# A change to a kernel

A Trainium2 kernel in raw Bass. Each change is traced through the code before it is run; then its result is given, and at the end why.

## The inputs

The reference program's inputs, by name, type and shape:

~~~text
x: float32 [32, 128, 128]
ctx_1024: float32 [32, 128, 128]
mask_1x1xSxS2_ik0: int32 [1, 1, 128, 128]
L0_attn_Wq: float32 [128, 128]
L0_attn_bq: float32 [128]
L0_attn_Wk: float32 [32, 128]
L0_attn_bk: float32 [32]
L0_attn_Wv: float32 [32, 128]
L0_attn_bv: float32 [32]
L0_attn_Wo: float32 [128, 128]
L0_attn_bo: float32 [128]
L0_xattn_w_q: float32 [128, 128]
L0_xattn_b_q: float32 [128]
L0_xattn_w_k: float32 [128, 128]
L0_xattn_b_k: float32 [128]
L0_xattn_w_v: float32 [128, 128]
L0_xattn_b_v: float32 [128]
L0_xattn_w_o: float32 [128, 128]
L0_xattn_b_o: float32 [128]
L0_ffn_sg_w: float32 [256, 128]
L0_ffn_su_w: float32 [256, 128]
L0_ffn_sd_w: float32 [128, 256]
L0_ffn_router_w: float32 [8, 128]
L0_ffn_routing_bias: float32 [8]
L0_ffn_wg: float32 [8, 256, 128]
L0_ffn_wu: float32 [8, 256, 128]
L0_ffn_wd: float32 [8, 128, 256]
L1_attn_Wq: float32 [1024, 128]
L1_attn_Wk: float32 [1024, 128]
L1_attn_Wv: float32 [1024, 128]
L1_attn_Wo: float32 [128, 1024]
L1_attn_rel_bias: float32 [32, 16]
L1_xattn_Wq: float32 [128, 128]
L1_xattn_bq: float32 [128]
L1_xattn_Wk: float32 [128, 128]
L1_xattn_bk: float32 [128]
L1_xattn_Wv: float32 [128, 128]
L1_xattn_bv: float32 [128]
L1_xattn_Wo: float32 [128, 128]
L1_xattn_bo: float32 [128]
L1_ffn_router_w: float32 [128, 8]
L1_ffn_w1: float32 [8, 128, 128]
L1_ffn_w2: float32 [8, 128, 128]
L1_ffn_shared_gate_up: float32 [128, 256]
L1_ffn_shared_down: float32 [128, 128]
L1_ffn_shared_gate_w: float32 [128, 1]
~~~

## The kernel

This version passes the check below. Parts that the changes do not touch are left out, as marked.

~~~python
from contextlib import ExitStack
from dataclasses import dataclass
from typing import Callable
import numpy as np
import concourse.bass as bass
from concourse import mybir
ALU = mybir.AluOpType
ACT = mybir.ActivationFunctionType
AX = mybir.AxisListType
F32 = mybir.dt.float32
F32R = mybir.dt.float32r
BF16 = mybir.dt.bfloat16
I32 = mybir.dt.int32
B, S, D = 32, 128, 128
H, HD = 16, 8
G = 2
NG = B // G
GT = G * S
RING = 4
# ... lines 20 to 23 left out
ROWS = sum(hi - lo for lo, hi in WINDOWS) * HD
HALVES = 2
HH = H // HALVES
BASE = 64
TILE, SLOT = 32, 16
SHIFT = 2
FA, SA, LA, MA, VA = 5, 4, 3, 3, 3
EPS = 1e-5
class At:
    STEPS = G * RING
    def __init__(self, reg, k):
        self.reg, self.k = reg, k
    def batch(self, mul, add=0):
        if self.reg is None:
            return self.k * mul + add
        return self.reg * (self.STEPS * mul) + (self.k * mul + add)
    def group(self, mul, add=0):
        if self.reg is None:
            return (self.k // G) * mul + add
        return self.reg * (self.STEPS // G * mul) + ((self.k // G) * mul + add)
    def turn(self, mul, add=0, ahead=0):
        k = (self.k + ahead) // self.STEPS + add
        return mul * k if self.reg is None else self.reg * mul + mul * k
    def pair(self, mul, ahead=0, add=0):
        k = (self.k // G + ahead) // 2 + add
        return mul * k if self.reg is None else self.reg * (self.STEPS // G // 2 * mul) + mul * k
    def has(self, lo, hi):
        return self.reg is not None or lo <= self.k <= hi
def need(engine, semaphore, value):
    if isinstance(value, int) and value <= 0:
        return
    engine.wait_ge(semaphore, value)
# ... lines 56 to 91 left out
def steps(engine, emit, first, loops, last):
    k = first
    for loop_from, loop_to in loops:
        for k in range(k, loop_from):
            emit(At(None, k))
        with engine.Fori(0, (loop_to - loop_from) // At.STEPS) as i:
            for k in range(loop_from, loop_from + At.STEPS):
                emit(At(i, k))
        k = loop_to
    for k in range(k, last + 1):
        emit(At(None, k))
def joined_steps(engine, lead, lead_emit, emit, first, loops, last, handed=None, ask=0):
# ... lines 104 to 125 left out
        self.lead = None
    def steps(self):
        return range(self.lead.first, self.lead.begun)
class Prepare:
    LATE = 2
    PIECES = 4
# ... lines 132 to 134 left out
        at = [n * i // self.PIECES for i in range(self.PIECES + 1)]
# ... lines 136 to 151 left out
        source, by_rel_dram, _ = self.by_rel
# ... lines 153 to 155 left out
        _, by_rel_dram, bias = self.by_rel
# ... lines 157 to 165 left out
        whole, hi, _ = self.split_pieces()[i]
# ... lines 167 to 172 left out
        staging, _, halves, total, factor = self.folds[i]
# ... lines 174 to 183 left out
    SLOTS = 8
    def __init__(self, nc, ctx):
        def sb(label, shape):
            return ctx.enter_context(nc.sbuf_tensor(label, shape, F32))
        self.stats = sb("norm_stats", [S, self.SLOTS, 6])
        self.moments = sb("norm_moments", [S, self.SLOTS, 2])
        self.var_eps = sb("norm_var_eps", [S, self.SLOTS])
# ... lines 191 to 201 left out
    def finish(self, nc, pool, slot, batch, n, var_ready, count, finished, step=None, moments=None, var_eps=None):
        ring, these, plain = slice(slot, slot + n), bass.ds(batch, n), slice(0, n)
        moments, var_eps = moments or self.moments, var_eps or self.var_eps
        if step in (None, 0):
            nc.gpsimd.tensor_tensor(var_eps[:, ring], moments[:, ring, 1], self.eps[:, plain], ALU.add).then_inc(var_ready, 1)
        if step in (None, 1):
            nc.gpsimd.tensor_tensor(self.mean[:, these], moments[:, ring, 0], self.one[:, plain], ALU.mult)
        if step in (None, 2):
            pool.wait_ge(var_ready, count)
            nc.gpsimd.tensor_tensor(self.rstd[:, these], var_eps[:, ring], self.minus_half[:, plain], ALU.pow).then_inc(finished, 1)
# ... lines 212 to 218 left out
class Opening:
    PIECES = (0, 4, 8, 16, 24, 32)
    def __init__(self, nc, sem, ctx, a, x_sb, norm, ident, identb, by_rel):
        def sb(label, shape, dt=F32):
            return ctx.enter_context(nc.sbuf_tensor(f"load_{label}", shape, dt))
        self.a, self.x_sb, self.norm, self.ident, self.identb, self.by_rel = a, x_sb, norm, ident, identb, by_rel
# ... lines 225 to 229 left out
        self.stats, self.moments, self.var_eps = sb("stats", [S, B, 6]), sb("moments", [S, B, 2]), sb("var_eps", [S, B])
        self.ident_step, self.stats_taken, self.moments_ready = sem("ident_step"), sem("stats_taken"), sem("moments_ready")
        self.var_ready, self.rstd_ready = sem("var_ready"), sem("rstd_ready")
# ... lines 233 to 241 left out
        part = slice(these.start, these.stop)
# ... lines 243 to 253 left out
        ident, ident_step = self.ident, self.ident_step
# ... lines 255 to 261 left out
    def finish(self, nc, pool, i):
        these = self.batches(i)
        pool.wait_ge(self.moments_ready, i + 1)
        self.norm.finish(nc, pool, these.start, these.start, len(these), self.var_ready, i + 1, self.rstd_ready, None, self.moments, self.var_eps)
# ... lines 266 to 287 left out
def head_attention(nc, sem, name, x_sb, norm, ident, identb, QK, layers, mask, scale, prepare, opening, make_lead, staging, make_follow, handed):
    with ExitStack() as ctx:
        tiles = ExitStack()
        def sb(label, shape, dt=F32):
            return tiles.enter_context(nc.sbuf_tensor(f"{name}_{label}", shape, dt))
        def psum(label, shape, dt=F32):
            return tiles.enter_context(nc.psum_tensor(f"{name}_{label}", shape, dt))
# ... lines 295 to 300 left out
        lead = None if make_lead is None else make_lead(tiles, ps_max, ps_exp, ps_pv, ps_out, ps_xv, ps_qk)
        NL = len(layers)
        NB_ALL, NG_ALL = NL * B, NL * NG
        kv_src = [source for _, source in layers]
        wq, wk, wv, wo = ([sb(f"w{c}{i}", [D, D]) for i in range(NL)] for c in "qkvo")
        bq, bk, bv = ([sb(f"b{c}{i}", [D, 1]) for i in range(NL)] for c in "qkv")
        bo = [sb(f"bo{i}", [S, D]) for i in range(NL)]
        xn = sb("xn", [S, G, D])
        xnT = [sb(f"xnT{p}", [D, GT]) for p in range(RING)]
# ... lines 310 to 338 left out
        moments_ready, var_ready, rstd_ready = sem("moments_ready"), sem("var_ready"), sem("rstd_ready")
# ... lines 340 to 343 left out
        xn_ready = sem("xn_ready")
# ... lines 345 to 347 left out
        qk_made = sem("qk_made")
        qk_ready = sem("qk_ready")
        v_made = sem("v_made")
        v_ready = sem("v_ready")
# ... lines 352 to 367 left out
        o_ready = sem("o_ready")
# ... lines 369 to 372 left out
        x_done = sem("x_done")
# ... lines 374 to 377 left out
        FIRST, LAST = -2 * FA - 1, NB_ALL + 2
        LOOPS = [(i * B + 4, i * B + (20 if NL > 1 else 12)) for i in range(NL)]
# ... lines 380 to 394 left out
        def slot(t, ahead=0):
# ... lines 396 to 417 left out
        def sp_program(sp):
# ... lines 419 to 435 left out
            def emit(t):
                if t.has(1 - MA, NB_ALL - MA):
                    p, j = (t.k + MA - 1) // G % RING, (t.k + MA - 1) % G
                    turned = shiftT[(t.k + MA - 1) % 2]
                    sp.wait_ge(shiftT_ready, t.batch(1, MA))
                    apart(sp, t, turns_sp)
                    for half in range(HALVES):
                        at = half * BASE + ROWS
# ... lines 444 to 652 left out
        def act_program(act):
# ... lines 654 to 662 left out
            def emit(t):
                now, nxt, prev = t.has(0, NB_ALL - 1), t.has(1 - MA, NB_ALL - MA), t.has(1, NB_ALL)
                front = t.k % 2 == 0 and t.has(-2 * FA, 2 * NG_ALL - 2 - 2 * FA)
# ... lines 666 to 733 left out
        def pe_program(pe):
# ... lines 735 to 783 left out
            def values(t, u):
# ... lines 785 to 790 left out
                for i, h in enumerate(heads):
                    at = half * HH + h
# ... lines 793 to 834 left out
            def turn_o(t):
                pe.wait_ge(o_ready, t.batch(1, 0))
                need(pe, x_done, t.batch(1, -1))
                nc.tensor.transpose(ps_out[:, 0, :], o_tok[:].rearrange("s h d -> s (h d)"), ident[:]).then_inc(oT_made, 1)
# ... lines 839 to 842 left out
            def emit(t):
                even = t.k % 2 == 0
                now, nxt, prev = t.has(0, NB_ALL - 1), t.has(1 - MA, NB_ALL - MA), t.has(1, NB_ALL)
                front = even and t.has(-2 * FA, 2 * NG_ALL - 2 - 2 * FA)
# ... lines 847 to 873 left out
                if t.reg is None:
                    if t.k == NB_ALL - 3:
                        pe.wait_ge(max_taken, UNITS * NB_ALL)
                        pe.wait_ge(v_ready, NG_ALL)
                    for j in FRONTS.get(t.k, ()):
                        follow.pe_front(pe, Turn(None, j))
            joined_steps(pe, lead, lead and lead.pe, emit, FIRST, LOOPS, LAST, handed)
# ... lines 881 to 887 left out
@dataclass
class Lead:
    pool: Callable
# ... lines 891 to 896 stand in the diff
    join: int
    begun: int
    rstd_ready: object
    qk_ready: object
    biased: object
    pT_ready: object
    v_ready: object
# ... lines 904 to 916 stand in the diff
    E = sb("E", [S, KVH, S])
    sums = sb("sums", [S, KVH])
    recip = sb("recip", [S, KVH])
# ... lines 920 to 927 left out
    ps_k, ps_q = bank_k, bank_q
    moments_ready, var_ready, rstd_ready, turns_pool = sem("moments_ready"), sem("var_ready"), sem("rstd_ready"), sem("turns_pool")
    xn_ready, xT_made, xT_ready = sem("xn_ready"), sem("xT_made"), sem("xT_ready")
    qk_made, qk_ready, v_made, v_ready = sem("qk_made"), sem("qk_ready"), sem("v_made"), sem("v_ready")
    scored, biased, max_ready, exp_done = sem("scored"), sem("biased"), sem("max_ready"), sem("exp_done")
    recip_ready, probs_ready = sem("recip_ready"), sem("probs_ready")
# ... lines 934 to 941 stand in the diff
        pool = nc.gpsimd
        if t.reg is None and t.k == FIRST:
            pool.sem_inc(rstd_ready, norm.SLOTS // G)
        if t.k % 2 == 1 and t.has(3, B + 1):
            pool.wait_ge(moments_ready, t.group(1, 0))
            apart(pool, t, turns_pool)
            norm.finish(nc, pool, (t.k - 3) % norm.SLOTS, t.group(G, -G), G, var_ready, t.group(1, 0), rstd_ready)
    dve = nc.vector
    def normalise(t):
        need(dve, xT_made, t.group(1, FG + 1))
        for j in range(G):
            last = norm.normalise(nc, xn[:, j, :], x_sb, t.group(G, (FG + 1) * G + j))
        last.then_inc(xn_ready, 1)
    def dve_step(t):
# ... lines 956 to 962 left out
        if t.has(-AHEAD, B - 1 - AHEAD):
            p = (t.k + AHEAD) % 2
            dve.wait_ge(scored, t.batch(1, AHEAD + 1))
            need(dve, exp_done, t.batch(1, AHEAD - 1))
            nc.vector.tensor_tensor(scores[p][:], ps_scores[:, :, 0:2 * S].rearrange("q r (j k) -> q r j k", j=2), bias[:], ALU.add).then_inc(biased, 1)
            dve.wait_ge(biased, t.batch(1, AHEAD + 1))
            nc.vector.tensor_reduce(neg_max[p][:], scores[p][:].rearrange("q r j k -> q (r j) k"), AX.X, ALU.max, negate=True).then_inc(max_ready, 1)
        if t.has(0, B - 1):
            dve.wait_ge(pv_done, t.batch(1, 1))
            need(dve, y_made, t.batch(1, 0))
            nc.vector.tensor_copy(oT[:], ps_o[:, 0:2, :]).then_inc(o_ready, 1)
        if not even and t.has(-2 * FG - 1, 2 * NG - 2 * FG - 3):
            normalise(t)
        if t.has(0, B - 1):
            dve.wait_ge(y_made, t.batch(1, 1))
            xb = row(x_sb, t.batch(1, 0))
            nc.vector.tensor_tensor(xb, ps_xy[:, GT:GT + D], xb, ALU.add).then_inc(x_done, 1)
        if t.has(1, B):
            dve.wait_ge(x_done, t.batch(1, 0))
            apart(dve, t, turns_dve)
            norm.take_stats(nc, x_sb, (t.k - 1) % norm.SLOTS, t.batch(1, -1)).then_inc(stats_taken, 1)
        if even and t.has(2, B):
            dve.wait_ge(stats_taken, t.batch(1, 0))
            apart(dve, t, turns_dve)
            dve.wait_ge(rstd_ready, t.group(1, 0))
            apart(dve, t, turns_dve)
            for j in range(G):
                last = norm.aggregate(nc, (t.k - 2 + j) % norm.SLOTS)
            last.then_inc(moments_ready, 1)
    act = nc.scalar
    def act_step(t):
        now = t.has(0, B - 1)
        front = t.k % 2 == 0 and t.has(-2 * FG, 2 * NG - 2 - 2 * FG)
        if now:
            act.wait_ge(pT_made, t.batch(1, 1))
            need(act, pv_done, t.batch(1, 0))
            nc.scalar.copy(probsT[:], ps_pT[:]).then_inc(pT_ready, 1)
        if front:
            act.wait_ge(xT_made, t.group(1, FG + 1))
            need(act, qk_made, t.group(2, 0))
            need(act, v_made, t.group(1, 0))
            nc.scalar.copy(xnT[par(t, 2 * FG)][:], ps_xy[:, 0:GT]).then_inc(xT_ready, 1)
        if t.has(-2, B - 3):
            act.wait_ge(max_ready, t.batch(1, 3))
            need(act, probs_ready, t.batch(1, 2))
            for s in range(KVH):
                last = nc.scalar.activation(E[:, s, :], scores[t.k % 2][:, s // 2, s % 2, :], ACT.Exp, bias=neg_max[t.k % 2][:, s:s + 1], accum_out=sums[:, s:s + 1])
            last.then_inc(exp_done, 1)
        if front:
            for i, (dst, src) in enumerate(((Q, ps_q), (K, ps_k))):
                act.wait_ge(qk_made, t.group(2, 2 * FG + i + 1))
                if i == 0:
                    need(act, scored, t.batch(1, 0))
                nc.scalar.copy(dst[par(t, 2 * FG)][:], src[:]).then_inc(qk_ready, 1)
        if t.k % 2 == 1 and t.has(-1, 2 * NG - 3):
            act.wait_ge(v_made, t.group(1, 2))
            need(act, pv_done, t.batch(1, -1))
            nc.scalar.copy(V[par(t, 1)][:], ps_v[:]).then_inc(v_ready, 1)
    pe = nc.tensor
    def pe_step(t):
        even = t.k % 2 == 0
        now = t.has(0, B - 1)
        front = even and t.has(-2 * FG, 2 * NG - 2 - 2 * FG)
        if now:
            pe.wait_ge(probs_ready, t.batch(1, 1))
            need(pe, pT_ready, t.batch(1, 0))
            for s in range(KVH):
                last = nc.tensor.transpose(ps_pT[:, s, :], probs[:, s, :], ident[:])
            last.then_inc(pT_made, 1)
        if t.has(-AHEAD, B - 1 - AHEAD):
            p, b = par(t, AHEAD), (t.k + AHEAD) % G
            pe.wait_ge(qk_ready, t.group(2, 2 * ((t.k % G + AHEAD) // G) + 2))
            need(pe, biased, t.batch(1, AHEAD))
            for r in range(2):
                rows = slice(r * WD, (r + 1) * WD)
                for j in range(2):
                    last = nc.tensor.matmul(ps_scores[:, r, j * S:(j + 1) * S], Q[p][rows, j, b * S:(b + 1) * S], K[p][rows, j, b * S:(b + 1) * S],
                                            start=True, stop=True)
            last.then_inc(scored, 1)
        if front:
            pe.wait_ge(xn_ready, t.group(1, FG + 1))
            need(pe, x_done, t.batch(1, 0))
            for b in range(G):
                last = nc.tensor.transpose(ps_xy[:, b * S:(b + 1) * S], xn[:, b, :], ident[:])
            last.then_inc(xT_made, 1)
        if now:
            p, b = par(t), t.k % G
            pe.wait_ge(pT_ready, t.batch(1, 1))
            pe.wait_ge(v_ready, t.group(1, 1))
            need(pe, o_ready, t.batch(1, 0))
            for j in range(2):
                for r in range(2):
                    h = 2 * j + r
                    last = nc.tensor.matmul(ps_o[r * WD:(r + 1) * WD, j, :], V[p][:, b, h * WD:(h + 1) * WD], probsT[:, 2 * r + j, :], start=True, stop=True)
            last.then_inc(pv_done, 1)
        if front:
            pe.wait_ge(xT_ready, t.group(1, FG + 1))
            need(pe, qk_ready, t.group(2, 2 * FG))
            for weight, dst in ((wq, ps_q), (wk, ps_k)):
                for j in range(2):
                    last = nc.tensor.matmul(dst[:, j, :], weight[:, j * 128:(j + 1) * 128], xnT[par(t, 2 * FG)][:], start=True, stop=True)
                last.then_inc(qk_made, 1)
        if not even and t.has(-1, 2 * NG - 3):
            pe.wait_ge(xT_ready, t.group(1, 2))
            need(pe, v_ready, t.group(1, 1))
            for b in range(G):
                last = nc.tensor.matmul(ps_v[:, b, :], xnT[par(t, 1)][:, b * S:(b + 1) * S], wv[:], start=True, stop=True)
            last.then_inc(v_made, 1)
        if now:
            pe.wait_ge(o_ready, t.batch(1, 1))
            need(pe, x_done, t.batch(1, 0))
# ... lines 1074 to 1080 stand in the diff
EXP = 8
SLOTS = 16
CHUNKS = (
    [(None, True)] * 2 + [(e, True) for e in range(EXP) for _ in range(2)],
    [(e, False) for e in range(EXP)] + [(EXP, True)],
)
class Turn(At):
    STEPS = 2
# ... lines 1089 to 1118 left out
def experts(nc, sem, name, x_sb, norm, ident, QK, w, small, matrices, layer, out, ctx, normed, over):
# ... lines 1120 to 1125 left out
    GATES = 2 if n_up == C else 3
    HB = 3 if n_up == C else 6
    LAG = HB // 3 + 2
    def sb(label, shape, dt=F32, stack=ctx):
        return stack.enter_context(nc.sbuf_tensor(f"{name}_{label}", shape, dt))
# ... lines 1131 to 1147 left out
    xn = [spare[0][:, p].rearrange("s (a d) -> s a d", a=MG) for p in range(2)]
    xnT = [spare[1][:, p] for p in range(2)]
# ... lines 1150 to 1154 left out
    xn_ready, xT_made, xnT_ready, xh_ready = sem("xn_ready"), sem("xT_made"), sem("xnT_ready"), sem("xh_ready")
# ... lines 1156 to 1158 left out
    def psum(label, shape):
        return ctx.enter_context(nc.psum_tensor(f"{name}_{label}", shape, F32))
    act_out = [sb(f"act_out{b}", [128, MT]) for b in range(HB)]
    shared_out = [sb(f"shared_out{b}", [128, MT]) for b in range(2)]
    hidden = [sb(f"hidden{b}", [128, MT]) for b in range(HB)]
# ... lines 1164 to 1167 left out
    ps_y = psum("ps_y", [D, 2, MT])
    ps_gate = psum("ps_gate", [128, GATES, MT])
    ps_up = psum("ps_up", [128, UPS, MT])
    ps_xT = ps_y
# ... lines 1172 to 1176 left out
    hi_ready, lo_dve, lo_pool = sem("hi_ready"), sem("lo_dve"), sem("lo_pool")
    down_done, y_copied, y_turned, x_added = sem("down_done"), sem("y_copied"), sem("y_turned"), sem("x_added")
    stats_taken, moments_ready = sem("stats_taken"), sem("moments_ready")
    var_ready, rstd_ready = sem("var_ready"), sem("rstd_ready")
# ... lines 1181 to 1183 left out
    AHEAD = GATES
    HEAD_ROWS = 2
    share_head, x_stored = sem("share_head"), sem("x_stored")
    FIRST, LAST, LOOP_FROM, LOOP_TO = -1, NMG + 1, 3, NMG - 1
    both = [c for c in range(C) if chunks[c][0] is not None and chunks[c][1]]
# ... lines 1189 to 1205 left out
    def wait_lo(engine, t, c, group=0):
# ... lines 1207 to 1580 left out
W = S
HALF_B = B // 2
# ... lines 1583 to 1585 left out
F = 256
def sparse_experts(nc, sem, name, x_sb, norm, ident, QK, w, small, matrices, ctx, normed, over, blank, ahead):
    def sb(label, shape, dt=F32, stack=ctx):
        return stack.enter_context(nc.sbuf_tensor(f"{name}_{label}", shape, dt))
    def psum(label, shape):
        return ctx.enter_context(nc.psum_tensor(f"{name}_{label}", shape, F32))
# ... lines 1592 to 1594 left out
    xnT = [sb(f"xnT{p}", [D, MT]) for p in range(2)]
# ... lines 1596 to 1603 left out
    before, ones = sb("before", [S, S], BF16), sb("ones", [S, S], BF16)
    above = tables[:, 0:COUNTS]
    earlier = tables[:, COUNTS:COUNTS + EXP * EXP].rearrange("s (e i) -> s e i", e=EXP)
    starts = tables[:, COUNTS + EXP * EXP:COUNTS + EXP * EXP + PER_HALF]
    spare = [q[:, 0].rearrange("r h t -> r (h t)").bitcast(F32).rearrange("r (p c) -> r p c", p=2) for q in QK]
    xn = [spare[g // 2][:, g % 2].rearrange("s (a d) -> s a d", a=MG) for g in range(NMG)]
# ... lines 1610 to 1621 left out
    hidden = [sb(f"hidden{p}", [S, F]) for p in range(3)]
    hT_hi = [sb(f"hT_hi{p}", [128, F], F32R) for p in range(3)]
    hT_lo = [sb(f"hT_lo{p}", [128, F], F32R) for p in range(3)]
    xs = [sb(f"xs{p}", [S, D]) for p in range(RING)]
    rh = [sb(f"rh{p}", [D, W], F32R) for p in range(3)]
    rl = [sb(f"rl{p}", [D, W], F32R) for p in range(3)]
# ... lines 1628 to 1630 left out
    stats, moments, var_eps = sb("stats", [S, B, 6]), sb("moments", [S, B, 2]), sb("var_eps", [S, B])
    xs_dram = [nc.dram_tensor(f"{name}_xs_dram{h}", (PER_HALF * W, D), F32).ap() for h in range(2)]
    y_dram = [nc.dram_tensor(f"{name}_y_dram{h}", (PER_HALF * W, D), F32).ap() for h in range(2)]
    ps_y0 = psum("ps_y0", [S, MT])
    ps_xT = psum("ps_xT", [D, 2, MT])
    ps_gu = psum("ps_gu", [S, 2, 2 * F])
    ps_hT = psum("ps_hT", [128, 2, MT])
    ps_y1 = psum("ps_y1", [S, MT])
    ps_y = [ps_y1, ps_y0]
    ps_logits = ps_y0[:].rearrange("s (b e) -> s b e", e=SLOTS)
    ps_where = [ps_xT[:, h, 0:(HALF_B + 1) * EXP].rearrange("s (b e) -> s b e", e=EXP) for h in range(2)]
    small_loaded, preset, blanked, cleared = sem("small_loaded"), sem("preset"), sem("blanked"), sem("cleared")
    xn_ready, xT_made, xnT_ready, xh_ready, xl_ready = sem("xn_ready"), sem("xT_made"), sem("xnT_ready"), sem("xh_ready"), sem("xl_ready")
    logits_made, route_step, squashed, marked = sem("logits_made"), sem("route_step"), sem("squashed"), sem("marked")
    counted, placed, mapped = sem("counted"), sem("placed"), sem("mapped")
    scattered = [sem.keep(f"scattered{h}") for h in range(2)]
    xs_loaded = [sem(f"xs_loaded{p}") for p in range(RING)]
    rT_made, rh_ready, rl_ready = sem("rT_made"), sem("rh_ready"), sem("rl_ready")
    first_done, act_ready, hidden_ready, hT_made = sem("first_done"), sem("act_ready"), sem("hidden_ready"), sem("hT_made")
    hi_ready, lo_ready, last_done, half_added, y_out = sem("hi_ready"), sem("lo_ready"), sem("last_done"), sem("half_added"), sem("y_out")
    y_stored = [sem(f"y_stored{p}") for p in range(RING)]
    loaded = [sem.keep(f"gathered{p}") for p in range(GATHERS)]
    mixed, stats_taken, moments_ready, var_ready, rstd_ready = sem("mixed"), sem("stats_taken"), sem("moments_ready"), sem("var_ready"), sem("rstd_ready")
    SHARED = 32
    ROUTED = 2 * PER_HALF
    UNITS_ALL = B + ROUTED
    TURN_IN, LAG, TURN_H = 5, 3, 1
# ... lines 1658 to 1664 stand in the diff
        return u if u < SHARED else u - ROUTED
    def unit_of(b):
        return b if b < SHARED else b + ROUTED
    def exists(u):
# ... lines 1669 to 1674 stand in the diff
    def stored_of(u):
        return (u - SHARED) // RING + 1
    def half(h, n):
        return slice(h * n // 2, (h + 1) * n // 2)
# ... lines 1679 to 1693 left out
    def sp_rest(sp):
        over(sp)
        for u in range(SHARED - 8, UNITS_ALL + 1):
            n = u + 8
            if exists(n) and routed(n):
                sp.wait_ge(scattered[half_of(n)], 16 * 2 * HALF_B)
                need(sp, rT_made, n - SHARED - RING + 1)
                sp.dma_start(xs[n % RING][:], rows_of(xs_dram, n)).then_inc(xs_loaded[n % RING], 16)
            n = u - 1
            if exists(n) and routed(n):
                sp.wait_ge(y_out, n + 1)
                sp.dma_start(rows_of(y_dram, n), y_sb[n % RING][:]).then_inc(y_stored[n % RING], 16)
    def pool_front(pool, t):
        if t.k == -1:
            pool.sem_inc(xl_ready, 1)
        if t.has(0, NMG - 1):
            pool.wait_ge(xh_ready, t.batch(1, 2))
# ... lines 1711 to 1716 stand in the diff
        for h in range(2):
            pool.wait_ge(placed, h + 1)
            pool.wait_ge(xn_ready, NMG // 2 * (h + 1))
            for b in range(h * HALF_B, (h + 1) * HALF_B):
                if b == 2:
                    pool_front(pool, Turn(None, NMG - 1))
                if b > h * HALF_B:
                    pool.wait_ge(scattered[h], 16 * 2 * (b - h * HALF_B))
                for choice in range(2):
                    pool.indirect_dma_start(xs_dram[h], bass.IndirectOffsetOnAxis(index[:, choice, b:b + 1], 0), xn[b // MG][:, b % MG, :], None).then_inc(scattered[h], 16)
        for h in range(2):
            for p in range(RING):
# ... lines 1729 to 1734 stand in the diff
                for choice in range(2):
# ... lines 1736 to 1747 stand in the diff
            for j in range(MG):
                last = norm.normalise(nc, xn[t.k + 1][:, j, :], x_sb, t.batch(MG, MG + j))
            last.then_inc(xn_ready, 1)
    step = 0
# ... lines 1752 to 1779 left out
    def route_count(dve, h):
        these = half(h, B)
        nc.vector.tensor_tensor(many[:, h, 0:HALF_B, :], chosen[:, 0, these], chosen[:, 1, these], ALU.add).then_inc(marked, 1)
# ... lines 1783 to 1823 left out
    def dve_rest(dve):
        over(dve)
        route_place(dve, 0)
        def make_hidden(u):
            dve.wait_ge(act_ready, u + 1)
            need(dve, hT_made, u - 2)
            nc.vector.tensor_tensor(hidden[u % 3][:], act_out[u % 3][:], ps_gu[:, u % 2, F:], ALU.mult).then_inc(hidden_ready, 1)
        def take_lo(u):
            dve.wait_ge(hi_ready, u + 1)
            need(dve, last_done, u - 2)
            nc.vector.tensor_tensor(hT_lo[u % 3][:], ps_hT[:, u % 2, 0:F], hT_hi[u % 3][:].bitcast(F32), ALU.subtract).then_inc(lo_ready, 1)
        def take_x_lo(u):
# ... lines 1836 to 1842 stand in the diff
            to = y_sb[u % RING][:] if routed(u) else row(x_sb, batch_of(u))
            if routed(u):
                need(dve, y_stored[u % RING], 16 * (stored_of(u) - 1))
                nc.vector.tensor_copy(to, high).then_inc(half_added, 1)
            else:
                nc.vector.tensor_tensor(to, high, to, ALU.add).then_inc(half_added, 1)
            dve.wait_ge(half_added, u + 1)
            nc.vector.tensor_tensor(to, low, to, ALU.add).then_inc(y_out, 1)
        def mix(b):
            dve.wait_ge(y_out, unit_of(b) + 1)
            for choice in range(2):
                n = 2 * b + choice
                dve.wait_ge(loaded[n % GATHERS], 16 * (n // GATHERS + 1))
                if choice == 1:
                    dve.wait_ge(mixed, n)
                nc.vector.scalar_tensor_tensor(row(x_sb, b), gathered[n % GATHERS][:], weight[:, choice, b:b + 1], row(x_sb, b), ALU.mult, ALU.add).then_inc(mixed, 1)
            dve.wait_ge(mixed, 2 * b + 2)
            nc.vector.bn_stats(stats[:, b, :], row(x_sb, b)).then_inc(stats_taken, 1)
            dve.wait_ge(stats_taken, b + 1)
            nc.vector.bn_aggr(moments[:, b, :], stats[:, b, :]).then_inc(moments_ready, 1)
        for u in range(FIRST, LAST + 1):
# ... lines 1864 to 1884 left out
            if u == SECOND["place"]:
                route_place(dve, 1)
            if u == SECOND["map"]:
# ... lines 1888 to 1903 stand in the diff
        if t.k == -1:
            act.sem_inc(xnT_ready, 1)
            act.sem_inc(xh_ready, 1)
        if t.has(0, NMG - 1):
            act.wait_ge(xT_made, t.batch(1, 1))
            need(act, logits_made, t.batch(1, 0))
            need(act, xl_ready, t.batch(1, 0))
            nc.scalar.copy(xnT[t.k % 2][:], ps_xT[:, t.k % 2, :]).then_inc(xnT_ready, 1)
            nc.scalar.copy(xh[:, bass.ds(t.batch(MT), MT)], ps_xT[:, t.k % 2, :]).then_inc(xh_ready, 1)
# ... lines 1913 to 1918 left out
    def act_rest(act):
        over(act)
        def squash(u):
            act.wait_ge(first_done, u + 1)
            need(act, hidden_ready, u - 2)
            nc.scalar.activation(act_out[u % 3][:], ps_gu[:, u % 2, 0:F], ACT.Silu).then_inc(act_ready, 1)
        def take_hi(u):
            act.wait_ge(hT_made, u + 1)
            need(act, last_done, u - 2)
            nc.scalar.copy(hT_hi[u % 3][:], ps_hT[:, u % 2, 0:F]).then_inc(hi_ready, 1)
        def take_x_hi(u):
# ... lines 1930 to 1936 stand in the diff
            if exists(u + TURN_H):
                take_hi(u + TURN_H)
            if exists(u + TURN_IN) and routed(u + TURN_IN):
                take_x_hi(u + TURN_IN)
            if u == FIRST:
# ... lines 1942 to 1949 stand in the diff
            pe.wait_ge(small_loaded, 48)
            pe.sem_inc(logits_made, 1)
        if t.has(0, NMG - 1):
            pe.wait_ge(xn_ready, t.batch(1, 1))
            need(pe, xh_ready, t.batch(1, 0))
            for j in range(MG):
                last = nc.tensor.transpose(ps_xT[:, t.k % 2, j * S:(j + 1) * S], xn[t.k][:, j, :], ident[:])
            last.then_inc(xT_made, 1)
# ... lines 1958 to 1965 left out
    def pe_rest(pe):
        over(pe)
        expert = {}
        def first_products(u):
            if routed(u):
# ... lines 1971 to 1974 left out
                high, low = (m[:, bass.ds(expert[u] * 4, 4), :].rearrange("d a f -> d (a f)") for m in (gate_up_hi, gate_up_lo))
                pe.wait_ge(rl_ready, n + 1)
                x_hi, x_lo = rh[n % 3][:], rl[n % 3][:]
            else:
                high, low = (m[:, 0:4, :].rearrange("d a f -> d (a f)") for m in (gate_up_hi, gate_up_lo))
# ... lines 1980 to 1984 left out
            nc.tensor.matmul(out, x_hi, high, start=True, stop=False, skip_group_check=True)
            nc.tensor.matmul(out, x_hi, low, start=False, stop=False, skip_group_check=True)
            nc.tensor.matmul(out, x_lo, high, start=False, stop=True, skip_group_check=True).then_inc(first_done, 1)
        def turn_h(u):
            pe.wait_ge(hidden_ready, u + 1)
            need(pe, lo_ready, u - 1)
            for c in range(2):
                last = nc.tensor.transpose(ps_hT[:, u % 2, c * W:(c + 1) * W], hidden[u % 3][:, c * 128:(c + 1) * 128], ident[:])
            last.then_inc(hT_made, 1)
        def last_products(u):
            pe.wait_ge(lo_ready, u + 1)
            need(pe, y_out, u - 1)
            if u == 1:
                pe.wait_ge(squashed, 3)
            out = ps_y[u % 2][:, 0:2 * D]
            for c in range(2):
                at = bass.ds(expert[u] * 2 + c, 1) if routed(u) else slice(c, c + 1)
                both = down[:, at].rearrange("f a p d -> f (a p d)")
                these = slice(c * W, (c + 1) * W)
                nc.tensor.matmul(out, hT_hi[u % 3][:, these], both, start=c == 0, stop=False, skip_group_check=True)
                last = nc.tensor.matmul(out, hT_lo[u % 3][:, these], both, start=False, stop=c == 1, skip_group_check=True)
            last.then_inc(last_done, 1)
# ... lines 2007 to 2017 stand in the diff
            rows = many[:, h].rearrange("s b e -> s (b e)")
            nc.tensor.matmul(ps_where[h].rearrange("s b e -> s (b e)"), before[:], rows, start=True, stop=False, skip_group_check=True)
            for b in range(HALF_B):
                last = nc.tensor.matmul(ps_where[h][:, b + 1:, :], ones[:], many[:, h, b, :].unsqueeze(1).to_broadcast([S, HALF_B - b, EXP]),
                                        start=False, stop=b == HALF_B - 1, skip_group_check=True)
            last.then_inc(counted, 1)
        for u in range(FIRST, LAST + 1):
# ... lines 2025 to 2030 left out
            if exists(u + TURN_IN) and routed(u + TURN_IN):
                turn_in(u + TURN_IN)
            if u == FIRST:
                count(0)
                pe_front(pe, Turn(None, NMG - 1))
            if u == FIRST + 1:
# ... lines 2037 to 2044 stand in the diff
def decoder(nc, a, out):
    scale = HD ** -0.5
    with ExitStack() as ctx:
        def sb(stack, label, shape, dt=F32):
            return stack.enter_context(nc.sbuf_tensor(label, shape, dt))
        x_sb = sb(ctx, "x_sb", [S, B, D])
        norm = Norm(nc, ctx)
        ident, identb = sb(ctx, "ident", [D, D]), sb(ctx, "identb", [D, D], BF16)
        bias = sb(ctx, "bias", [S, 2, 2, S])
        QK = [sb(ctx, f"QK{p}", [D, 2, HH, GT], BF16) for p in range(RING)]
        sems, first_sems, ahead = Semaphores(nc), Semaphores(nc), Ahead()
        finished, handed = nc.alloc_semaphore("finished"), nc.alloc_semaphore("handed")
        def heads(sem, name, layers, mask, prepare, opening, make_lead, staging, make_follow):
            names = ("q", "k", "v", "o", "bq", "bk", "bv", "bo")
            return head_attention(nc, sem, name, x_sb, norm, ident, identb, QK, [({c: a[f"{layer}_{c}"] for c in names}, kv) for layer, kv in layers],
# ... lines 2060 to 2082 left out
        def mixture(sem, layer, small, made):
            name = f"experts{layer}"
            def follow(stack, normed, over, blank):
                w = {c: a[f"{name}_{c}"] for c in ("router", "router_bias", "rank")}
                if layer == 0:
                    w["tables"] = a[f"{name}_tables"]
                    return sparse_experts(nc, sem, name, x_sb, norm, ident, QK, w, small, made, stack, normed, over, blank, ahead)
                return experts(nc, sem, name, x_sb, norm, ident, QK, w, small, made, layer, out, stack, normed, over)
            return follow
        with ExitStack() as shared:
            folded = [sb(shared, f"shared1_{c}", [D, FEAT]) for c in "qkvo"]
            with ExitStack() as first:
                made = matrices(first, 0)
                small = router_tiles(first, 0)
                with ExitStack() as staging:
                    by_rel = sb(staging, "by_rel", [D, RELS])
                    by_rel_dram = nc.dram_tensor("by_rel_dram", (KVH, S, RELS), F32)
# ... lines 2100 to 2103 left out
                    opening = Opening(nc, first_sems.stage("load"), staging, a, x_sb, norm, ident, identb, by_rel)
# ... lines 2105 to 2108 left out
            with ExitStack() as second:
                made = matrices(second, 1)
                small = router_tiles(second, 1)
                with ExitStack() as staging:
                    shared_sem = sems.stage("shared1")
                    def lead(stack, *banks):
                        ahead.lead = shared_heads(nc, shared_sem, "shared1", x_sb, norm, ident, folded, bias, stack, *banks)
                        first_sems.release()
                        return ahead.lead
                    late = heads(sems.stage("cross1"), "cross1", (("cross1", a["ctxT"]),), (a["mask"], a["maskT"]), Prepare(splits(staging, 1, made)), None,
                          lead, staging, mixture(sems.stage("experts1"), 1, small, made))
        with nc.Block() as block:
            @block.sync
            def _(sp):
# ... lines 2123 to 2127 left out
            def _(pool):
# ... lines 2129 to 2135 left out
            def _(dve):
# ... lines 2137 to 2140 left out
            def _(act):
# ... lines 2142 to 2145 left out
            def _(pe):
# ... lines 2147 to 2166 left out
def layout(i):
# ... lines 2168 to 2180 left out
    def padded(*columns):
        m = np.zeros((columns[0].shape[0], SLOTS), np.float32)
        at = 0
# ... lines 2184 to 2197 left out
    F = f["w1"].shape[2]
# ... lines 2199 to 2225 left out
~~~

## The check

Each version is built for the chip and then run in the instruction-level simulator with its race detector on. The run must end, and the outputs must be finite and agree with the reference within bounds. A version can fail by a data race, a semaphore race, a deadlock, NaN or inf, wrong values, a read of memory that it has not written, or a refusal by the build. The simulator fills memory that was never written with NaN and refuses most reads of bytes that still belong to an earlier tile. The race detector takes semaphore waits and drains, with what follows from them, as order. Queue order serves between TensorE's matmuls and transposes, except in the row-tile case below; on another engine it does not order a compute instruction's write after an earlier compute instruction's read, whatever the distance. It also counts as data races, when nothing orders them, two engines on one PSUM bank and 32-partition quadrant, reads included; two matmuls from different row tiles of one tiling mode into one bank and quadrant; and two Pool instructions in which different Q7 cores both read or both write the same 16 partitions, the cores being counted from each operand's start partition. A wait on an engine's compute instruction covers its earlier compute instructions. Most reads of SBUF or PSUM bytes last written under another tensor's name are refused, padding included.

## Change 1, to the kernel above

~~~diff
--- before.py
+++ after.py
@@ -891,6 +891,8 @@
     dve: Callable
     act: Callable
     pe: Callable
+    act_early: Callable
+    pe_early: Callable
     first: int
     loops: list
     last: int
@@ -904,13 +906,13 @@
     o_ready: object
     x_done: object
 def shared_heads(nc, sem, name, x_sb, norm, ident, folded, bias, ctx, bank_scores, bank_pT_v, bank_o, bank_xy, bank_k, bank_q):
-    def sb(label, shape, dt=F32):
-        return ctx.enter_context(nc.sbuf_tensor(f"{name}_{label}", shape, dt))
+    def sb(label, shape, dt=F32, side="left"):
+        return ctx.enter_context(nc.sbuf_tensor(f"{name}_{label}", shape, dt, side=side))
     wq, wk, wv, wo = folded
-    xn = sb("xn", [S, G, D])
-    xnT = [sb(f"xnT{p}", [D, GT]) for p in range(RING)]
-    Q = [sb(f"Q{p}", [128, 2, GT]) for p in range(RING)]
-    K = [sb(f"K{p}", [128, 2, GT]) for p in range(RING)]
+    xn = sb("xn", [S, G, D], side="right")
+    xnT = [sb(f"xnT{p}", [D, GT], side="right") for p in range(RING)]
+    Q = [sb(f"Q{p}", [128, 2, GT], side="right") for p in range(RING)]
+    K = [sb(f"K{p}", [128, 2, GT], side="right") for p in range(RING)]
     V = [sb(f"V{p}", [S, G, FEAT]) for p in range(RING)]
     scores = [sb(f"scores{p}", [S, 2, 2, S]) for p in range(2)]
     neg_max = [sb(f"neg_max{p}", [S, KVH]) for p in range(2)]
@@ -934,8 +936,8 @@
     pT_made, pT_ready = sem("pT_made"), sem("pT_ready")
     pv_done, o_ready, y_made, x_done = sem("pv_done"), sem("o_ready"), sem("y_made"), sem("x_done")
     stats_taken, turns_dve = sem("stats_taken"), sem("turns_dve")
-    FG, AHEAD = 3, 3
-    FIRST, LAST, LOOPS = -2 * FG - 1, B + 1, [(8, 16)]
+    FG, AHEAD, BEGUN = 3, 3, 14
+    FIRST, LAST, LOOPS = -2 * FG - 1, B + 1, [(BEGUN, BEGUN + At.STEPS)]
     def par(t, off=0):
         return ((t.k + off) // G) % RING
     def pool_step(t):
@@ -1074,7 +1076,29 @@
             for j in range(2):
                 last = nc.tensor.matmul(ps_xy[:, GT:GT + D], oT[:, j, :], wo[:, j * D:(j + 1) * D], start=j == 0, stop=j == 1)
             last.then_inc(y_made, 1)
-    return Lead(pool_step, dve_step, act_step, pe_step, FIRST, LOOPS, LAST, 2 * NG - 2 * FG - 1, 8, rstd_ready, qk_ready, biased, pT_ready, v_ready, o_ready, x_done)
+    def act_early(front, part):
+        if part == 0:
+            act.wait_ge(xT_made, front + 1)
+            nc.scalar.copy(xnT[front][:], ps_k[:, 0, :]).then_inc(xT_ready, 1)
+        else:
+            act.wait_ge(qk_made, 2 * front + part)
+            nc.scalar.copy((Q, K)[part - 1][front][:], ps_k[:]).then_inc(qk_ready, 1)
+    def pe_early(front, part):
+        if part == 0:
+            pe.wait_ge(xn_ready, front + 1)
+            need(pe, qk_ready, 2 * front)
+            for b in range(G):
+                last = nc.tensor.transpose(ps_k[:, 0, b * S:(b + 1) * S], xn[:, b, :], ident[:])
+            last.then_inc(xT_made, 1)
+        else:
+            if part == 1:
+                pe.wait_ge(xT_ready, front + 1)
+            else:
+                pe.wait_ge(qk_ready, 2 * front + 1)
+            for j in range(2):
+                last = nc.tensor.matmul(ps_k[:, j, :], (wq, wk)[part - 1][:, j * 128:(j + 1) * 128], xnT[front][:], start=True, stop=True)
+            last.then_inc(qk_made, 1)
+    return Lead(pool_step, dve_step, act_step, pe_step, act_early, pe_early, FIRST, LOOPS, LAST, 2 * NG - 2 * FG - 1, BEGUN, rstd_ready, qk_ready, biased, pT_ready, v_ready, o_ready, x_done)
 MG = 4
 NMG = B // MG
 MT = MG * S
@@ -1658,7 +1682,8 @@
     FIRST, LAST = -LAG, UNITS_ALL
     SECOND = {"logits": 0, "squash": 1, "find0": 3, "mark0": 4, "find1": 5, "mark1": 6, "count": 7, "place": 8, "map": 10}
     MIX_FROM, MIX_EACH = SHARED + PER_HALF + 6, 2
-    MIX_LAST = LAST + 1
+    LEAD_UNIT, LEAD_ALONE, LEAD_MIX = UNITS_ALL - 14, -3, -2
+    LEAD_FRONT, ONE_TURN = (LEAD_UNIT, LEAD_UNIT + 6), LEAD_UNIT
     def routed(u):
         return SHARED <= u < SHARED + ROUTED
     def batch_of(u):
@@ -1669,6 +1694,9 @@
         return 0 <= u < UNITS_ALL
     def half_of(u):
         return (u - SHARED) // PER_HALF
+    def xT_of(u):
+        n = u - SHARED
+        return ps_xT[:, 0 if u >= ONE_TURN else n % 2, 0:W]
     def rows_of(dram, u):
         j = (u - SHARED) % PER_HALF
         return dram[half_of(u)][j * W:(j + 1) * W]
@@ -1711,6 +1739,9 @@
             tokens = bass.ds(t.batch(MT), MT)
             nc.gpsimd.tensor_tensor(xl[:, tokens], xnT[t.k % 2][:], xh[:, tokens].bitcast(F32), ALU.subtract).then_inc(xl_ready, 1)
     def pool_rest(pool):
+        def finish(i):
+            pool.wait_ge(moments_ready, norm.SLOTS * (i + 1))
+            norm.finish(nc, pool, norm.SLOTS * i, norm.SLOTS * i, norm.SLOTS, var_ready, i + 1, rstd_ready, None, moments, var_eps)
         over(pool)
         ahead.lead.pool(At(None, ahead.steps()[0]))
         pool.wait_ge(cleared, 32 * CLEARS)
@@ -1729,6 +1760,8 @@
                 last = max(u for u in range(SHARED, SHARED + (h + 1) * PER_HALF) if u % RING == p)
                 pool.wait_ge(y_stored[p], 16 * stored_of(last))
             for b in range(h * HALF_B, (h + 1) * HALF_B):
+                if b == h * HALF_B + 12:
+                    finish(2 * h)
                 for n in range(2 * b - 2, 2 * b):
                     if n >= 0:
                         pool.wait_ge(loaded[n % GATHERS], 16 * (n // GATHERS + 1))
@@ -1736,12 +1769,12 @@
                     n = 2 * b + choice
                     need(pool, mixed, n - GATHERS + 1)
                     pool.indirect_dma_start(gathered[n % GATHERS][:], None, y_dram[h], bass.IndirectOffsetOnAxis(index[:, choice, b:b + 1], 0)).then_inc(loaded[n % GATHERS], 16)
-            for i in range(2 * h, 2 * h + 2):
-                pool.wait_ge(moments_ready, norm.SLOTS * (i + 1))
-                norm.finish(nc, pool, norm.SLOTS * i, norm.SLOTS * i, norm.SLOTS, var_ready, i + 1, rstd_ready, None, moments, var_eps)
-        pool.wait_ge(rstd_ready, 4)
+            if h == 0:
+                finish(1)
         for k in ahead.steps()[1:]:
             ahead.lead.pool(At(None, k))
+        finish(3)
+        pool.wait_ge(rstd_ready, 4)
     def dve_front(dve, t):
         if t.has(-1, NMG - 2):
             normed(dve, t.k + 1)
@@ -1836,7 +1869,7 @@
             n = u - SHARED
             dve.wait_ge(rh_ready, n + 1)
             need(dve, first_done, u - 2)
-            nc.vector.tensor_tensor(rl[n % 3][:], ps_xT[:, n % 2, 0:W], rh[n % 3][:].bitcast(F32), ALU.subtract).then_inc(rl_ready, 1)
+            nc.vector.tensor_tensor(rl[n % 3][:], xT_of(u), rh[n % 3][:].bitcast(F32), ALU.subtract).then_inc(rl_ready, 1)
         def take_out(u):
             dve.wait_ge(last_done, u + 1)
             high, low = ps_y[u % 2][:, 0:D], ps_y[u % 2][:, D:2 * D]
@@ -1888,16 +1921,18 @@
                 route_map(dve, 1)
             if (u - MIX_FROM) % MIX_EACH == 0 and 0 <= u - MIX_FROM < MIX_EACH * HALF_B:
                 mix((u - MIX_FROM) // MIX_EACH)
-            if 0 <= u - MIX_LAST <= LAST - MIX_LAST:
-                mix(HALF_B + u - MIX_LAST)
+            if u == LEAD_FRONT[0]:
+                dve.wait_ge(rstd_ready, 1)
+                ahead.lead.dve(At(None, -7))
+            if u == LEAD_FRONT[1]:
+                ahead.lead.dve(At(None, -5))
         dve.wait_ge(rstd_ready, 2)
-        left = list(range(HALF_B + LAST - MIX_LAST + 1, B))
-        for k in ahead.steps():
+        for k in range(LEAD_ALONE, ahead.steps().stop):
+            if k == 9:
+                dve.wait_ge(rstd_ready, 3)
             ahead.lead.dve(At(None, k))
-            if left:
-                mix(left.pop(0))
-        for b in left:
-            mix(b)
+            if 0 <= k - LEAD_MIX < HALF_B:
+                mix(HALF_B + k - LEAD_MIX)
         dve.wait_ge(moments_ready, B)
         dve.wait_ge(rstd_ready, 4)
     def act_front(act, t):
@@ -1930,7 +1965,7 @@
             n = u - SHARED
             act.wait_ge(rT_made, n + 1)
             need(act, first_done, u - 2)
-            nc.scalar.copy(rh[n % 3][:], ps_xT[:, n % 2, 0:W]).then_inc(rh_ready, 1)
+            nc.scalar.copy(rh[n % 3][:], xT_of(u)).then_inc(rh_ready, 1)
         for u in range(FIRST, LAST + 1):
             if exists(u + LAG):
                 squash(u + LAG)
@@ -1942,8 +1977,11 @@
                 act_front(act, Turn(None, NMG - 1))
             if u == SECOND["squash"]:
                 route_squash(act, 1)
+            for front, at in enumerate(LEAD_FRONT):
+                if u - at in (2, 4, 6):
+                    ahead.lead.act_early(front, (u - at) // 2 - 1)
         act.wait_ge(hi_ready, UNITS_ALL)
-        for k in ahead.steps():
+        for k in range(LEAD_ALONE, ahead.steps().stop):
             ahead.lead.act(At(None, k))
     def pe_front(pe, t):
         if t.k == -1:
@@ -2007,11 +2045,11 @@
         def turn_in(u):
             n = u - SHARED
             pe.wait_ge(xs_loaded[n % RING], 16 * (n // RING + 1))
-            need(pe, rl_ready, n - 1)
+            need(pe, rl_ready, n if u >= ONE_TURN else n - 1)
             if n < 2:
                 pe.wait_ge(placed, 2)
                 pe.wait_ge(xh_ready, NMG + 1)
-            nc.tensor.transpose(ps_xT[:, n % 2, 0:W], xs[n % RING][:], ident[:]).then_inc(rT_made, 1)
+            nc.tensor.transpose(xT_of(u), xs[n % RING][:], ident[:]).then_inc(rT_made, 1)
         def count(h):
             pe.wait_ge(marked, h + 1)
             pe.wait_ge(xh_ready, NMG + h)
@@ -2037,8 +2075,12 @@
                 pe_front(pe, Turn(None, NMG))
             if u == SECOND["count"]:
                 count(1)
+            for front, at in enumerate(LEAD_FRONT):
+                if u - at in (1, 3, 5):
+                    ahead.lead.pe_early(front, (u - at) // 2)
         pe.wait_ge(last_done, UNITS_ALL)
-        for k in ahead.steps():
+        pe.wait_ge(y_out, UNITS_ALL)
+        for k in range(LEAD_ALONE, ahead.steps().stop):
             ahead.lead.pe(At(None, k))
     return Follow(sp_start, sp_clear, sp_tables, sp_rest, pool_blank, pool_front, pool_rest, dve_front, dve_logits, dve_choose, dve_combine, dve_rest,
                   act_front, act_route, act_rest, pe_front, pe_rest)
~~~

### Trace

1. Hunks in order.
   - `Lead` gains `act_early` and `pe_early`.
   - `xn`, `xnT`, `Q`, `K` of shared1 move to `side="right"`.
   - `begun` goes from 8 to 14, and the loop becomes (14, 22).
   - The early functions use `ps_k` alone for transpose, Q and K, with `xT_made`, `xT_ready`, `qk_made`, `qk_ready`.
   - Constants: `LEAD_UNIT = UNITS_ALL - 14`, `LEAD_ALONE = -3`, `LEAD_MIX = -2`.
   - `xT_of` pins `ps_xT` half 0 from `ONE_TURN` on, and `turn_in` waits `rl_ready` n instead of n-1.
   - Pool: finish(0) and finish(2) move inside the gather loops, finish(1) stays, and finish(3) goes after the lead steps.
   - DVE: steps -7 and -5 run inside the unit loop, and mixing of the second half is spread over k = -2..13.
   - ACT and PE get the early calls and start at k = -3. PE also waits `y_out`.

2. Right-side space. `xn` takes 1 KiB per partition, `xnT` 4 x 1 KiB, `Q` 4 x 2 KiB and `K` 4 x 2 KiB, so 21 KiB move. The left side shrinks by the same amount. The other allocations are mostly left out, so neither the total nor what lies under the right end during the experts stage can be formed. The move does fit the need: all the tiles that the early fronts write before the unit loop ends are among these.

3. Is the `ps_xT` half switch safe? Let L = `ONE_TURN`. `turn_in(L)` waits `rl_ready` >= n, so `take_x_lo` of tiles 0..n-1 is complete. Each of those waited `rh_ready`, so both readers of both halves are finished. Later turns reuse half 0 under the same wait. In loop unit L+1, where `pe_early(0, 0)` is issued, `turn_in(L+6)` has already waited past every turn that used half 1. The three users (`turn_in`, `take_x_hi`, `take_x_lo`) all go through `xT_of(u)`.

4. Could that tighter wait hang? PE unit u turns in u+5 and waits for `take_x_lo(u+4)`, which DVE issues in unit u-1. That needs `take_x_hi(u+4)` in ACT unit u-1 and `first_done` u+2, which PE issued no later than its unit u-1. No cycle forms.

5. `ps_k` bank. `ps_k` is `bank_k`, handed in from `ps_xv`, whose allocation is left out. In the experts stage, `ps_y0` takes 1 bank, `ps_xT` 2, `ps_gu` 2, `ps_hT` 2 and `ps_y1` 1, all eight. Only `ps_xT` half 1 becomes free, so the change depends on `ps_k` being that bank. The printed lines neither prove nor deny it.

6. Early handshake, front 0.
   - DVE step -7: `need(xT_made, -4+4=0)`, normalise batches 0 and 1, `xn_ready` = 1.
   - PE at L+1 waits that and transposes two 128-column blocks into `ps_k[:, 0]`.
   - ACT at L+2 waits `xT_made` 1, writes `xnT[0]`, `xT_ready` = 1.
   - PE at L+3 writes Q products, `qk_made` = 1. ACT at L+4 copies, `qk_ready` = 1.
   - PE at L+5 waits `qk_ready` 1 and writes K products. ACT at L+6 copies, `qk_ready` = 2.

   Front 1: DVE step -5 needs `xT_made` 1, and PE at L+7 needs `xn_ready` 2 and `qk_ready` 2. Its last ACT copy is at L+12, inside LAST = L+14. `ps_k` is 2 x 256 fp32, one bank. Every overwrite follows the ACT read.

7. Do the ordinary steps pick up the counts? PE k=-3 waits `qk_ready` -4+6 = 2. PE k=-2 front waits `xn_ready` 3 (DVE k=-3 gives it) and `qk_ready` -2+6 = 4. ACT k=-2 waits `xT_made` 3 and `qk_made` 5. PE k=-1 V products read `xnT[0]` after `xT_ready` 1. All agree with two finished fronts. Skipped fronts k=-6 and -4 are exactly those replaced. DVE lines 956 to 962 are left out.

8. Banks at the handover. PE waits `last_done` and `y_out`, both `UNITS_ALL`. `last_done` implies `lo_ready` and `hidden_ready`, so `ps_gu` and `ps_hT` are read out, `y_out` covers `ps_y`, and step 3 covers `ps_xT` but for the last turn, whose readers are done before DVE's last `y_out`. That closes reuse by scores.

9. Statistics. Step -7 reads batches 0 and 1 after `rstd_ready` 1, from finish(0), which followed `moments_ready` 8. This orders DVE's own `x_sb` writes too. k=-1 reads batches 6 and 7, k=1 reads 8 and 9 (`rstd_ready` 2 waited), k=7 reads 14 and 15. k=9 reads 16 and 17, with the wait for 3 placed just before it. k=13 reads 20 and 21, and `rstd_ready` 4 is waited afterwards, before batch 24 at k=17.

10. Does the DVE wait for `rstd_ready` 1 hang? finish(0) comes before the gathers of batch 12. Gather 23 needs `mixed` >= 24 - `GATHERS`. The mix of i is at SHARED+`PER_HALF`+6+2i, and both `PER_HALF` and `GATHERS` are left out. With `PER_HALF` 39, ten batches (`mixed` 20) precede L, which is enough for `GATHERS` of 4 or more.

11. The tighter cycle is at lead k=10. DVE waits lead `rstd_ready` 5. Pool's preset gives `norm.SLOTS // G` = 4, and the fifth comes from pool step k=3, after all second-half gathers. Gather n=63 needs `mixed` >= 64 - `GATHERS`. DVE has then mixed up to batch 16+9+2 = 27, so `mixed` is 56. This works for `GATHERS` >= 8 and hangs for fewer. The placement of finish at +12 points to 8: gather 23 would then need `mixed` 16, exactly the eight batches finish(0) waits for. The printed lines do not settle the constant.

12. Other waits for that schedule. finish(2) needs `moments_ready` 24: batch 23 is mixed at k=5, before DVE's wait at k=9. Gather 55 needs `mixed` 56-8 = 48, reached at k=5. finish(3) needs 32: batch 31 is mixed at k=13. Pool k=13 needs lead moments 6, given by DVE k=12. Had finish(3) stayed before the lead steps, k=10 would have hung, and its move avoids that. `range(LEAD_ALONE, 14)` covers mixes 16..31 once each.

13. Loop start at 14. It is even, and the loop is eight steps long, one whole `RING` turn. Every engine's early part ends at `steps().stop` = 14, and the loop (14, 22) stays inside batches 0..31. `join` is unchanged. The joined loop code is left out.

14. Weighing. Every printed count closes. The riskiest new access is the PE write to `ps_k` during the unit loop; `rl_ready` n in `turn_in` closes it, given the bank match. What remains open is hidden: the bank map, the right-side bytes, and `GATHERS` in the k=10 cycle, where a deadlock would be the main alternative. The forecast is a pass.

Verdict before the run: it passes the check (chance of passing: 70 in 100).

### Result

The version passed the check. It also gave the right result on a Trainium2 chip.

## Why change 1 passed

A near version failed with a data race:

~~~text
PsumBankConflict: PSUM bank conflict (core 0): Activation READ(experts0_ps_xT) and the earlier PE WRITE(experts0_ps_xT) both use PSUM bank 1, partitions 0-31, and nothing orders them: the earlier instruction is PE instruction #3957 and engine Activation is only synchronized with PE instructions through #3947.
Prior Instruction I-19482 :  PE Matmult wait:S[experts0_xh_ready]>=9 out=[dt.float32@experts0_ps_xT_set+128:[[1024, 128], [1, 128]]] in=[dt.float32@ident_set:[[128, 128], [1, 128]], dt.float32@experts0_xs1_set:[[128, 128], [1, 128]]] start_tensor_calc=True stop_tensor_calc=True is_transpose=True tile_size=(128, 128) tile_position=(0, 0)  update:S[experts0_rT_made]++1
[cut]
~~~

From that version to this one (the hunks that bear on the fault; 16 others are left out):

~~~diff
--- before.py
+++ after.py
@@ -1077,5 +1077,27 @@
                 last = nc.tensor.matmul(ps_xy[:, GT:GT + D], oT[:, j, :], wo[:, j * D:(j + 1) * D], start=j == 0, stop=j == 1)
             last.then_inc(y_made, 1)
-    return Lead(pool_step, dve_step, act_step, pe_step, FIRST, LOOPS, LAST, 2 * NG - 2 * FG - 1, BEGUN, rstd_ready, qk_ready, biased, pT_ready, v_ready, o_ready, x_done)
+    def act_early(front, part):
+        if part == 0:
+            act.wait_ge(xT_made, front + 1)
+            nc.scalar.copy(xnT[front][:], ps_k[:, 0, :]).then_inc(xT_ready, 1)
+        else:
+            act.wait_ge(qk_made, 2 * front + part)
+            nc.scalar.copy((Q, K)[part - 1][front][:], ps_k[:]).then_inc(qk_ready, 1)
+    def pe_early(front, part):
+        if part == 0:
+            pe.wait_ge(xn_ready, front + 1)
+            need(pe, qk_ready, 2 * front)
+            for b in range(G):
+                last = nc.tensor.transpose(ps_k[:, 0, b * S:(b + 1) * S], xn[:, b, :], ident[:])
+            last.then_inc(xT_made, 1)
+        else:
+            if part == 1:
+                pe.wait_ge(xT_ready, front + 1)
+            else:
+                pe.wait_ge(qk_ready, 2 * front + 1)
+            for j in range(2):
+                last = nc.tensor.matmul(ps_k[:, j, :], (wq, wk)[part - 1][:, j * 128:(j + 1) * 128], xnT[front][:], start=True, stop=True)
+            last.then_inc(qk_made, 1)
+    return Lead(pool_step, dve_step, act_step, pe_step, act_early, pe_early, FIRST, LOOPS, LAST, 2 * NG - 2 * FG - 1, BEGUN, rstd_ready, qk_ready, biased, pT_ready, v_ready, o_ready, x_done)
 MG = 4
 NMG = B // MG
@@ -1660,5 +1683,6 @@
     SECOND = {"logits": 0, "squash": 1, "find0": 3, "mark0": 4, "find1": 5, "mark1": 6, "count": 7, "place": 8, "map": 10}
     MIX_FROM, MIX_EACH = SHARED + PER_HALF + 6, 2
-    LEAD_UNIT, LEAD_ALONE, LEAD_MIX = UNITS_ALL - 10, -3, -2
+    LEAD_UNIT, LEAD_ALONE, LEAD_MIX = UNITS_ALL - 14, -3, -2
+    LEAD_FRONT, ONE_TURN = (LEAD_UNIT, LEAD_UNIT + 6), LEAD_UNIT
     def routed(u):
         return SHARED <= u < SHARED + ROUTED
@@ -1671,15 +1695,7 @@
     def half_of(u):
         return (u - SHARED) // PER_HALF
-    def y_of(u):
-        if routed(u):
-            return ps_y0[:, 0:2 * D] if u % 2 else ps_y0[:, 2 * D:4 * D]
-        return ps_y0[:, 0:2 * D] if u % 2 else ps_y1[:, 0:2 * D]
-    def hT_of(u):
-        if routed(u):
-            return ps_hT[:, 1, 0:F] if u % 2 else ps_hT[:, 1, F:2 * F]
-        return ps_hT[:, u % 2, 0:F]
     def xT_of(u):
         n = u - SHARED
-        return ps_xT[:, 0, n % 2 * W:(n % 2 + 1) * W]
+        return ps_xT[:, 0 if u >= ONE_TURN else n % 2, 0:W]
     def rows_of(dram, u):
         j = (u - SHARED) % PER_HALF
@@ -2030,5 +2046,5 @@
             n = u - SHARED
             pe.wait_ge(xs_loaded[n % RING], 16 * (n // RING + 1))
-            need(pe, rl_ready, n - 1)
+            need(pe, rl_ready, n if u >= ONE_TURN else n - 1)
             if n < 2:
                 pe.wait_ge(placed, 2)
~~~

The easiest place to break was `ps_xT`. Half 1 is likely the bank lent early to `ps_k`; the bank map is not printed. The expert turns from `ONE_TURN` on must therefore fit in half 0 while ACT and DVE read each one out.

`xT_of` uses `0 if u >= ONE_TURN else n % 2`. Each half is 512 fp32, one bank, so earlier turns alternate banks. From `ONE_TURN` on, `need(pe, rl_ready, n if u >= ONE_TURN else n - 1)` holds turn n until both readers of turn n-1 are done.

The near version put both turns into one bank, `ps_xT[:, 0, n % 2 * W:(n % 2 + 1) * W]`, and kept the wait at n - 1. Its message shows a PE transpose of `experts0_xs1_set` to element offset 128, with `xh_ready` >= 9, which is `NMG + 1` and marks n < 2; `xs1` and the offset make it n = 1. Its `rl_ready` need was 0, so no wait. The ACT read is likely `take_x_hi` for n = 0, which waits `rT_made` 1 and `first_done` 30; by the message, what ACT had waited for ended before turn 1.

The deciding rule, stated by the message and by the Trainium skill's PSUM page: two engines on one bank and quadrant need an order even at disjoint columns. The page makes this a real chip error; the near version on a chip is not run.

The trace in hindsight. Step 3 decided it: `rl_ready` n frees both halves before each single-bank turn, and the turn where the near version raced, n = 1, comes before `ONE_TURN`, where turns alternate banks. Step 6 closes the early fronts through `ps_k`. The recount agrees: `qk_ready` 2 at k=-3 and 4 at k=-2, ten early mixes if `PER_HALF` is 39, 56 mixed before k=10, and 21 KiB moved. Steps 2, 5, 10 and 11 rested on left-out sizes, the bank map, `PER_HALF` and `GATHERS`; step 4 took the places of the DVE calls and of `first_products` from left-out lines, while the ACT call is printed. The pass shows that the space fits, that no bank conflict arises and that the k=10 cycle does not close.

To carry over. When a double-buffered PSUM tile is squeezed into one bank to free the other, check that each PE write waits for the previous turn's last reader on every engine; disjoint columns of the bank do not help.
